# A change to a kernel

A Trainium2 kernel in raw Bass. Each change is traced through the code before it is run; then its result is given, and at the end why.

## The inputs

The reference program's inputs, by name, type and shape:

~~~text
x: float32 [2, 256, 64, 64]
L0_conv_gamma: float32 [256]
L0_conv_beta: float32 [256]
L0_conv_W_in: float32 [1024, 256]
L0_conv_conv_w: float32 [512, 1, 4]
L0_conv_conv_b: float32 [512]
L0_conv_W_xp: float32 [48, 512]
L0_conv_W_dt: float32 [512, 16]
L0_conv_b_dt: float32 [512]
L0_conv_A_log: float32 [512, 16]
L0_conv_D: float32 [512]
L0_conv_W_out: float32 [256, 512]
L0_conv_W1: float32 [1024, 256]
L0_conv_b1: float32 [1024]
L0_conv_W2: float32 [256, 1024]
L0_conv_b2: float32 [256]
L0_ffn_W_gat: float32 [256, 16]
L0_ffn_att_src: float32 [4, 4]
L0_ffn_att_dst: float32 [4, 4]
L0_ffn_b_gat: float32 [16]
L0_ffn_ln_gamma: float32 [16]
L0_ffn_ln_beta: float32 [16]
L0_ffn_W1: float32 [4, 256, 512]
L0_ffn_b1: float32 [4, 512]
L0_ffn_W2: float32 [4, 512, 256]
L0_ffn_b2: float32 [4, 256]
L0_ffn_edge_index: int32 [2, 1048576]
L1_conv_weight: float32 [256, 256, 3, 3]
L1_conv_bias: float32 [256]
L1_conv_mask: float32 [256, 256, 6, 6]
L1_ffn_W_gat: float32 [256, 16]
L1_ffn_att_src: float32 [4, 4]
L1_ffn_att_dst: float32 [4, 4]
L1_ffn_b_gat: float32 [16]
L1_ffn_ln_gamma: float32 [16]
L1_ffn_ln_beta: float32 [16]
L1_ffn_W1: float32 [4, 256, 512]
L1_ffn_b1: float32 [4, 512]
L1_ffn_W2: float32 [4, 512, 256]
L1_ffn_b2: float32 [4, 256]
L1_ffn_edge_index: int32 [2, 1048576]
~~~

## The kernel

This version passes the check below. Parts that the changes do not touch are left out, as marked.

~~~python
from contextlib import ExitStack
import numpy as np
import concourse.bass as bass
from concourse import mybir
F32 = mybir.dt.float32
BF16 = mybir.dt.bfloat16
I32 = mybir.dt.int32
U32 = mybir.dt.uint32
ALU = mybir.AluOpType
ACT = mybir.ActivationFunctionType
AX = mybir.AxisListType
P = 128
B, C, HW = 2, 256, 64
L = HW * HW
M = B * L
KB = C // P
T = 512
# ... lines 18 to 28 left out
    def sb(self, name, shape, dt=F32):
        return self.ctx.enter_context(self.nc.sbuf_tensor(f"{self.name}_{name}", shape, dt))
    def ps(self, name, shape, dt=F32):
        return self.ctx.enter_context(self.nc.psum_tensor(f"{self.name}_{name}", shape, dt))
    def sem(self, name):
        s = self.nc.alloc_semaphore(name=f"{self.name}_{name}")
        self.sems.append(s)
        return s
# ... lines 37 to 64 left out
        sb, ps, sem = ph.sb, ph.ps, ph.sem
# ... lines 66 to 76 left out
        ones_mean, ident = sb("ones_mean", [P, P]), sb("ident", [P, P])
        d_diag = sb("d_diag", [P, HM, P])
        eps, one = sb("eps", [P, 1]), sb("one", [P, 1])
        xt, xc, y2, res = (sb(n, [P, KB, T]) for n in ("xt", "xc", "y2", "res"))
        yn = sb("yn", [P, B, KB, T])
        xm = sb("xm", [P, MB, T + 3])
        sq, ea = xm[:, 0:KB, 0:T], xm[:, :, 0:T]
# ... lines 84 to 93 left out
        bank = ps("bank", [P, 8, T])
        B_BANK, DBU, Y_BANK, TURN = 0, 2, 4, 6
        weights_in, a_exp, consts, dd_s, rows_out = (sem(n) for n in ("weights_in", "a_exp", "consts", "dd", "rows_out"))
        x_in_s, res_in, x_stored, out_free = sem("x_in"), sem("res_in"), sem("x_stored"), sem("out_free")
        mean, cent, sqd, var, lns, rst, nrm, yn_s = (sem(n) for n in ("mean", "cent", "sqd", "var", "lns", "rst", "nrm", "yn"))
# ... lines 99 to 119 left out
                def load(q, i, b):
                    if not is_first(q):
                        sp.wait_ge(cent, q)
                    sp.dma_start(xt[:], x_in[b].rearrange("(k p) t -> p k t", p=P)[:, :, bass.ds(i * T, T)]).then_inc(x_in_s, 16)
# ... lines 124 to 143 left out
                def load_residual(i, b):
                    sp.dma_start(res[:], x_in[b].rearrange("(k p) t -> p k t", p=P)[:, :, bass.ds(i * T, T)]).then_inc(res_in, 16)
# ... lines 146 to 231 left out
                def mean_of(q):
                    pe.wait_ge(x_in_s, 16 * q + 16)
                    if not is_first(q):
                        pe.wait_ge(relu_s, MB * q)
                    if not is_early(q):
                        pe.wait_ge(x1_s, KB * (q - 1))
                    for kb in range(KB):
                        mm = pe.matmul(bank[:, TURN], ones_mean[:], xt[:, kb], start=kb == 0, stop=kb == KB - 1)
                    mm.then_inc(mean, 1)
                def var_of(q):
                    pe.wait_ge(sqd, q + 1)
                    for kb in range(KB):
                        mm = pe.matmul(bank[:, TURN], ones_mean[:], sq[:, kb], start=kb == 0, stop=kb == KB - 1)
                    mm.then_inc(var, 1)
# ... lines 246 to 393 left out
                def square(q):
                    act.wait_ge(cent, q + 1)
                    if not is_first(q):
                        act.wait_ge(dt_s, q)
                    act.activation(sq, xc[:], ACT.Square).then_inc(sqd, 1)
                def root(q):
                    act.wait_ge(var, q + 1)
                    act.activation(bank[:, TURN], bank[:, TURN], ACT.Ln, bias=eps[:], scale=SCALE_BOTH).then_inc(lns, 1)
                    act.wait_ge(lns, q + 1)
                    act.activation(bank[:, TURN], bank[:, TURN], ACT.Exp, scale=-0.5).then_inc(rst, 1)
# ... lines 404 to 537 left out
                def centre(q):
                    dve.wait_ge(mean, q + 1)
                    if not is_first(q):
                        dve.wait_ge(yn_s, KB * q)
                    dve.tensor_tensor(xc[:], xt[:], bcast(bank[:, TURN], KB), ALU.subtract).then_inc(cent, 1)
# ... lines 543 to 618 left out
NB = M // P
HEADS, EXPERTS = 4, 4
HC = HEADS * EXPERTS
# ... lines 622 to 626 left out
SUB = T // P
# ... lines 628 to 640 left out
class Graph:
    def __init__(self, nc, ctx, name):
        def sb(n, shape, dt=F32):
            return ctx.enter_context(nc.sbuf_tensor(f"{name}_{n}", shape, dt))
        self.h = sb("h", [P, NB, TW])
        self.a_dst = sb("a_dst", [P, NB, HEADS])
        self.top = sb("top", [P, HEADS])
        self.last = sb("last", [P, TW])
        self.count = sb("count", [P, NB])
# ... lines 650 to 656 left out
        self.tn = nc.dram_tensor(f"{name}_tn", (B, C, L), F32, kind="Internal").ap()
def rows(ap, n=P):
# ... lines 659 to 662 left out
        sb, ps, sem = ph.sb, ph.ps, ph.sem
        w_gat = sb("w_gat", [P, KB, HC])
        att = sb("att", [P, 2, HC])
        ones_mean, eps = sb("ones_mean", [P, P]), sb("eps", [P, 1])
        xt, xc, sq, tn = (sb(n, [P, B, KB, T]) for n in ("xt", "xc", "sq", "tn"))
        lnv, rstd = sb("lnv", [P, T]), sb("rstd", [P, B, T])
        prod, part_top = sb("prod", [P, 2, SUB, HC]), sb("part_top", [P, HEADS])
# ... lines 670 to 675 left out
        weights_in, consts, free = (sem(n) for n in ("weights_in", "consts", "free"))
        x_loaded, stored = [sem("x_loaded0"), sem("x_loaded1")], [sem("stored0"), sem("stored1")]
        mean, cent, sqd, var, lns, rst, tn_s = (sem(n) for n in ("mean", "cent", "sqd", "var", "lns", "rst", "tn"))
        hp_s, h_s, prod_s, a_s, top_s, all_top, tabled, last_s = (sem(n) for n in ("hp", "h", "prod", "a", "top", "all_top", "tabled", "last"))
# ... lines 680 to 714 left out
                def mean_of(s, i, b):
                    pe.wait_ge(x_loaded[b], 16 * i + 16)
                    pe.wait_ge(cent, s + 1)
                    for kb in range(KB):
                        mm = pe.matmul(mean_b[:, b], ones_mean[:], xt[:, b, kb], start=kb == 0, stop=kb == KB - 1)
                    mm.then_inc(mean, 1)
# ... lines 721 to 746 left out
                def square(s, b):
                    act.wait_ge(cent, s + 3)
                    act.wait_ge(var, s + 1)
                    act.activation(sq[:, b], xc[:, b], ACT.Square).then_inc(sqd, 1)
# ... lines 751 to 768 left out
                def centre(s, b):
                    dve.wait_ge(mean, s + 1)
                    dve.wait_ge(tn_s, s + 1)
                    dve.wait_ge(sqd, s + 1)
                    dve.tensor_tensor(xc[:, b], xt[:, b], bcast(mean_b[:, b], KB), ALU.subtract).then_inc(cent, 1)
# ... lines 774 to 877 left out
     field_s, ff_s, him_s, rows_s, dsts_s, logit_s, lrelu_s, diff_s, weight_s, val_s, lo_s, rhs_s, sum_s, agg_s) = sems
    with ExitStack() as ctx:
        def sb(n, shape, dt=F32):
            return ctx.enter_context(nc.sbuf_tensor(f"{name}_{n}", shape, dt))
# ... lines 882 to 901 left out
        bank = ps("bank", [P, 3, 512])
# ... lines 903 to 1032 left out
        sb, ps, sem = ph.sb, ph.ps, ph.sem
# ... lines 1034 to 1058 left out
        rows_s = [sem("rows0"), sem("rows1")]
# ... lines 1060 to 1062 left out
        weights_in = sem("weights_in")
# ... lines 1064 to 1265 left out
def experts_phase(nc, name, w, g, x_in, x_out):
    with Phase(nc, name) as ph:
        sb, ps, sem = ph.sb, ph.ps, ph.sem
# ... lines 1269 to 1272 left out
        tmp, last_far, a = (sb(n, [P, NB, HC]) for n in ("tmp", "last_far", "a"))
        ahead = sb("ahead", [P, NB, EXPERTS, EXPERTS])
        mu, var, m1 = sb("mu", [P, NB]), sb("var", [P, NB]), sb("m1", [P, NB])
        eps = sb("eps", [P, 1])
        loaded, eps_s, diag, logit_s, lrelu_s, diff_s, exp_s = (
            sem(n) for n in ("loaded", "eps", "diag", "logit", "lrelu", "diff", "exp"))
        shift_s, far_s, last_far_s, own_s, den_s, sum_s, agg_s = (sem(n) for n in ("shift", "farc", "last_far", "own", "den", "sum", "agg"))
# ... lines 1280 to 1291 left out
        tn, xt, xo = (sb(n, [P, 2, KB, T]) for n in ("tn", "xt", "xo"))
# ... lines 1293 to 1298 left out
        consts = sem("consts")
        in_s, stored = [sem("in0"), sem("in1")], [sem("stored0"), sem("stored1")]
        free, gt_s, up_s, hid_s, down_s, bias_s, acc_s, turn_s, out_s = (
            sem(n) for n in ("free", "gt", "up", "hid", "down", "bias", "acc", "turn", "out"))
        E_ = EXPERTS
        with nc.Block() as block:
            @block.sync
            def _(sp):
                for t, n in ((b_gat, "b_gat"), (ln_g, "ln_gamma"), (ln_b, "ln_beta")):
                    sp.dma_start(t[:], rows(w[n])).then_inc(loaded, 16)
                with sp.Fori(0, TI) as i:
                    for b in range(B):
                        s = i * B + b
                        at = bass.ds(i * T, T)
# ... lines 1313 to 1316 left out
            def _(pool):
                pool.memset(ident[:], 0.0).then_inc(consts, 1)
                pool.wait_ge(consts, 1)
                pool.affine_select(out=ident[:], in_=ident[:], compare_op=ALU.not_equal, fill=1.0, base=0,
                                   pattern=[[-1, P]], channel_multiplier=1).then_inc(consts, 1)
# ... lines 1322 to 1334 left out
            def _(pe):
                pe.wait_ge(consts, 2)
                with pe.Fori(0, TI) as i:
                    for b in range(B):
                        s = i * B + b
                        pe.wait_ge(in_s[b], 32 * i + 32)
                        for e in range(E_ + 1):
# ... lines 1342 to 1347 left out
                            if e > 0:
                                pe.wait_ge(hid_s, FEB * (E_ * s + e) + FEB)
                                for sub in range(SUB):
                                    n = SUB * (E_ * s + e - 1) + sub
                                    pe.wait_ge(acc_s, n - 1 + SUB)
                                    half = down[:, sub % 2, 0]
# ... lines 1354 to 1363 left out
            def _(act):
# ... lines 1365 to 1385 left out
            def _(dve):
# ... lines 1387 to 1435 left out
                dve.tensor_tensor(s4[:], s4[:], col(var[:]).to_broadcast([P, NB, EXPERTS]), ALU.mult).then_inc(s4_s, 1)
# ... lines 1437 to 1442 left out
                for k in range(EXPERTS):
                    for j0, j1, op in ((0, k, ALU.is_ge), (k + 1, EXPERTS, ALU.is_gt)):
                        if j1 > j0:
                            dve.tensor_tensor(ahead[:, :, k, j0:j1], s4[:, :, j0:j1], s4[:, :, k:k + 1].to_broadcast([P, NB, j1 - j0]), op).then_inc(ahead_s, 1)
                    if k == 0:
                        dve.wait_ge(max_s, 1)
                        dve.tensor_tensor(e4[:], s4[:], col(m1[:]).to_broadcast([P, NB, EXPERTS]), ALU.subtract).then_inc(less_s, 1)
# ... lines 1450 to 1459 left out
                dve.tensor_tensor(g.gate[:], e4[:], col(m1[:]).to_broadcast([P, NB, EXPERTS]), ALU.mult).then_inc(gate_s, 1)
                dve.wait_ge(gate_s, 1)
                with dve.Fori(0, TI) as i:
                    for b in range(B):
# ... lines 1464 to 1486 left out
                        dve.tensor_tensor(xo[:, b], turned[:], xt[:, b], ALU.add).then_inc(out_s, 1)
TILE_OUT, TILE_IN, KERNEL = 4, 6, 3
NT = HW // TILE_OUT
TP = TILE_IN * TILE_IN
HALF_T = NT // 2
HALF_R = HW // 2
N_T = HALF_T * NT
ROWS = HALF_R + 2
WIDE = HW + 2
def kernel_points_phase(nc, name, w, points):
    with Phase(nc, name) as ph:
        sb, sem = ph.sb, ph.sem
        k9 = sb("k9", [P, KB, KERNEL, KERNEL, C])
        half = sb("half", [P, TILE_IN, KERNEL, C])
        mask = sb("mask", [P, TILE_IN, TILE_IN, C])
        s0, s1 = sb("s0", [P, TILE_IN, C]), sb("s1", [P, TILE_IN, C])
        one = sb("one", [P, 1])
        loaded, mask_in, step, masked = sem("loaded"), [sem(f"mask_in{k}") for k in range(TILE_IN)], sem("step"), sem("masked")
        one_s, kept = sem("one"), sem("kept")
# ... lines 1506 to 1508 left out
        with nc.Block() as block:
            @block.sync
            def _(sp):
                for kb in range(KB):
                    sp.dma_start(k9[:, kb].rearrange("p i j o -> p (i j o)"), k_d[:, kb]).then_inc(loaded, 16)
                for n, (kb, t) in enumerate(chunks):
                    if kb:
                        sp.wait_ge(masked, n - TILE_IN + 1)
                    sp.dma_start(mask[:, t], mask_d[:, kb, t]).then_inc(mask_in[t], 16)
            @block.gpsimd
            def _(pool):
                pool.memset(one[:], 1.0).then_inc(one_s, 1)
            @block.scalar
            def _(act):
                act.wait_ge(one_s, 1)
                for kb, t in chunks:
                    act.wait_ge(mask_in[t], 16 * kb + 16)
                    act.activation(mask[:, t], mask[:, t], ACT.Identity, scale=-1.0, bias=one[:]).then_inc(kept, 1)
            @block.vector
            def _(dve):
                done = [0]
                def then(ins):
                    ins.then_inc(step, 1)
                    done[0] += 1
                    dve.wait_ge(step, done[0])
                def expand(w0, w1, w2, out, n):
# ... lines 1535 to 1538 left out
                    for k, op in ((1, ALU.add), (2, ALU.subtract)):
                        then(dve.tensor_tensor(b, a, w1, op))
                        then(dve.tensor_scalar(out(k), b, -1.0 / 6, None, ALU.mult))
                    then(dve.scalar_tensor_tensor(out=a, in0=w0, scalar=0.25, in1=w2, op0=ALU.mult, op1=ALU.add))
                    for k, f in ((3, 0.5), (4, -0.5)):
                        then(dve.scalar_tensor_tensor(out=b, in0=w1, scalar=f, in1=a, op0=ALU.mult, op1=ALU.add))
                        then(dve.tensor_scalar(out(k), b, 1.0 / 6, None, ALU.mult))
                dve.wait_ge(loaded, 16 * KB)
                for kb in range(KB):
                    expand(k9[:, kb, 0], k9[:, kb, 1], k9[:, kb, 2], lambda t: half[:, t], KERNEL)
                    expand(half[:, :, 0], half[:, :, 1], half[:, :, 2], lambda u: points[:, kb, u], TILE_IN)
                    for t in range(TILE_IN):
                        n = kb * TILE_IN + t
                        dve.wait_ge(kept, n + 1)
                        dve.tensor_tensor(points[:, kb, :, t], points[:, kb, :, t], mask[:, t], ALU.mult).then_inc(masked, 1)
                dve.wait_ge(masked, KB * TILE_IN)
# ... lines 1555 to 1784 stand in the diff
        with nc.sbuf_tensor(f"{name}_near_key", [P, EC + PICKS], F32) as near_key, nc.sbuf_tensor(f"{name}_far_key", [P, EC], F32) as far_key:
            features_phase(nc, f"{name}_features", w, g, x_in, near_key, far_key)
            edges_phase(nc, f"{name}_edges", w, g, near_key, far_key)
            rest_passes(nc, f"{name}_rest", g, near_key, far_key, rest_sems)
        experts_phase(nc, f"{name}_experts", w, g, x_in, x_out)
def build(nc, a, out):
    x1, x2, x3 = (nc.dram_tensor(n, (B, C, L), F32, kind="Internal").ap() for n in ("x1", "x2", "x3"))
    rest_sems = [nc.alloc_semaphore(name=f"rest_{n}") for n in REST_SEMS]
    def layer(prefix):
        return {k[len(prefix):]: v for k, v in a.items() if k.startswith(prefix)}
    mamba_phase(nc, layer("L0_conv_"), a["x"], x1)
    graph_experts(nc, "g0", layer("L0_ffn_"), x1, x2, rest_sems)
    conv = layer("L1_conv_")
    with nc.sbuf_tensor("points", [P, KB, TILE_IN, TILE_IN, C], F32) as points:
        kernel_points_phase(nc, "kernels", conv, points)
# ... lines 1800 to 1824 left out
~~~

## The check

Each version is built for the chip and then run in the instruction-level simulator with its race detector on. The run must end, and the outputs must be finite and agree with the reference within bounds. A version can fail by a data race, a semaphore race, a deadlock, NaN or inf, wrong values, a read of memory that it has not written, or a refusal by the build. The simulator fills memory that was never written with NaN and refuses most reads of bytes that still belong to an earlier tile. The race detector takes semaphore waits and drains, with what follows from them, as order. Queue order serves between TensorE's matmuls and transposes, except in the row-tile case below; on another engine it does not order a compute instruction's write after an earlier compute instruction's read, whatever the distance. It also counts as data races, when nothing orders them, two engines on one PSUM bank and 32-partition quadrant, reads included; two matmuls from different row tiles of one tiling mode into one bank and quadrant; and two Pool instructions in which different Q7 cores both read or both write the same 16 partitions, the cores being counted from each operand's start partition. A wait on an engine's compute instruction covers its earlier compute instructions. Most reads of SBUF or PSUM bytes last written under another tensor's name are refused, padding included.

## Change 1, to the kernel above

~~~diff
--- before.py
+++ after.py
@@ -1555,230 +1555,418 @@
 def winograd_phase(nc, name, w, points, x_in, x_out):
     with Phase(nc, name) as ph:
         sb, ps, sem = ph.sb, ph.ps, ph.sem
-        ones_mean, eps, bias = sb("ones_mean", [P, P]), sb("eps", [P, 1]), sb("bias", [P, KB])
-        v = sb("v", [P, KB, ROWS, WIDE])
-        xt, sq = sb("xt", [P, 2, KB, T]), sb("sq", [P, KB, T])
-        r = sb("r", [P, TILE_IN, HALF_T, WIDE])
-        pts = sb("pts", [P, KB, TILE_IN, TILE_IN, N_T])
+        same, other = sb("same", [P, P]), sb("other", [P, P])
+        eps, bias = sb("eps", [P, 1]), sb("bias", [P, KB])
+        PHASE, RUN = TILE_OUT, NT + 1
+        SPAN, G3 = PHASE * RUN - 1, TILE_IN // 2
+        v = sb("v", [P, KB, ROWS, PHASE, RUN])
+        xt, sq, rstd = sb("xt", [P, 2, KB, T]), sb("sq", [P, KB, T]), sb("rstd", [P, 2, T])
+        xt_e, sq_e, rstd_e = sb("xt_e", [P, KB, HW]), sb("sq_e", [P, KB, HW]), sb("rstd_e", [P, HW])
+        r = sb("r", [P, KB, G3, HALF_T, SPAN])
+        pts = sb("pts", [P, TILE_IN, 2, KB, G3, N_T])
         prod = sb("prod", [P, TILE_IN, TILE_IN, N_T])
         s1 = sb("s1", [P, TILE_OUT, TILE_IN, N_T])
-        rstd = s1[:, :, :, :].rearrange("p a u n -> p (a u n)")
-        y = sb("y", [P, HALF_R, HW])
-        res = sb("res", [P, HALF_R * HW])
-        tmp = [sb(f"tmp{k}", [P, TILE_IN * N_T]) for k in range(2)]
+        y, res = sb("y", [P, HALF_R, HW]), sb("res", [P, HALF_R * HW])
+        tmp = sb("tmp", [P, 2 * TILE_OUT * N_T])
+        spare = s1[:].rearrange("p a u n -> p (a u n)")
         bank = ps("bank", [P, 8, T])
-        G4 = 4
-        n_g = TP // G4
-        consts, weights_in, res_in, stored = (sem(n) for n in ("consts", "weights_in", "res_in", "stored"))
-        x_loaded = [sem("x_loaded0"), sem("x_loaded1")]
-        mean, cent, sqd, var, lns, rst, v_s, clean = (sem(n) for n in ("mean", "cent", "sqd", "var", "lns", "rst", "v", "clean"))
-        rows_s, pts_s, prod_s, copied, out_s, step = (sem(n) for n in ("rows", "pts", "prod", "copied", "out", "step"))
-        pieces = [[(0, 8), (8, 8), (16, 8), (24, 8), (32, 1)], [(31, 1), (32, 8), (40, 8), (48, 8), (56, 8)]]
-        NP_ = len(pieces[0])
-        N_PX = sum(n for _, n in pieces[0]) * HW
-        def piece(s, k):
-            row, n = pieces[s % 2][k]
-            at = row + 1 - (s % 2) * HALF_R
-            begin = sum(m for _, m in pieces[s % 2][:k]) * HW
-            return s * NP_ + k, n * HW, slice(at, at + n), slice(begin, begin + n * HW)
+        RING, EDGE, VAR, CEN = 2, 2, 3, 4
+        N_G = 2 * TILE_IN
+        GN = G3 * N_T
+        consts, weights_in = sem("consts"), sem("weights_in")
+        x_in_s, xe_in, res_in, stored = [sem("x_in0"), sem("x_in1")], sem("xe_in"), sem("res_in"), sem("stored")
+        cen, sqd, var, lns, rst, norm_s = (sem(n) for n in ("cen", "sqd", "var", "lns", "rst", "norm"))
+        cen_e, sqd_e, var_e, lns_e, rst_e, norm_e = (sem(n) for n in ("cen_e", "sqd_e", "var_e", "lns_e", "rst_e", "norm_e"))
+        border_s, rtmp, rows_s, ctmp, pts_s = (sem(n) for n in ("border", "rtmp", "rows", "ctmp", "pts"))
+        prod_s, copied, sum_s, out_s, added = (sem(n) for n in ("prod", "copied", "sum", "out", "added"))
         n_steps = 2 * B
         x_px = x_in.rearrange("b (k p) t -> b p k t", p=P)
         o_px = x_out.rearrange("b (k p) t -> b p k t", p=P)
+        PIECES, PR = 4, T // HW
+        def first_row(s, j):
+            return (s % 2) * HALF_R + j * PR
+        def edge_row(s):
+            return HALF_R if s % 2 == 0 else HALF_R - 1
+        def at_row(s, row):
+            return row + 1 - (s % 2) * HALF_R
+        def edge_bank():
+            return bank[:, EDGE, 0:KB * HW].rearrange("p (k c) -> p k c", k=KB)
+        def edge_var():
+            return bank[:, EDGE, KB * HW:(KB + 1) * HW]
+        def phases(px):
+            return px.rearrange("p (r w q) -> p r q w", q=PHASE, w=NT)
+        def copies_until(n, g):
+            return (N_G + 2) * n + g + 1 + (2 if g > 0 else 0)
         with nc.Block() as block:
             @block.sync
             def _(sp):
+                def load_edge(s):
+                    if s:
+                        sp.wait_ge(cen_e, s)
+                    row = edge_row(s)
+                    sp.dma_start(xt_e[:], x_px[s // 2, :, :, row * HW:(row + 1) * HW]).then_inc(xe_in, 16)
+                def load(s, j):
+                    q = PIECES * s + j
+                    if q > 1:
+                        sp.wait_ge(cen, q - 1)
+                    row = first_row(s, j)
+                    sp.dma_start(xt[:, q % 2], x_px[s // 2, :, :, row * HW:(row + PR) * HW]).then_inc(x_in_s[q % 2], 16)
+                def load_residual(s, ob):
+                    n = KB * s + ob
+                    if n:
+                        sp.wait_ge(stored, 16 * n)
+                    sp.dma_start(res[:], x_px[s // 2, :, ob, (s % 2) * HALF_R * HW:(s % 2 + 1) * HALF_R * HW]).then_inc(res_in, 16)
+                load(0, 0)
+                load(0, 1)
+                load_edge(0)
                 with nc.allow_non_contiguous_dma(reason="a short vector"):
                     sp.dma_start(bias[:], w["bias"].rearrange("(k p) -> p k", p=P)).then_inc(weights_in, 16)
-                def load(s):
-                    for k, (row, n) in enumerate(pieces[s % 2]):
-                        q = s * NP_ + k
-                        if q > 1:
-                            sp.wait_ge(cent, q - 1)
-                        sp.dma_start(xt[:, q % 2, :, 0:n * HW], x_px[s // 2, :, :, row * HW:(row + n) * HW]).then_inc(x_loaded[q % 2], 16)
-                load(0)
+                load(0, 2)
+                load(0, 3)
                 for s in range(n_steps):
-                    b, h = s // 2, s % 2
+                    load_residual(s, 0)
                     if s + 1 < n_steps:
-                        load(s + 1)
-                    for ob in range(KB):
-                        if s or ob:
-                            sp.wait_ge(out_s, KB * s + ob)
-                        sp.dma_start(res[:], x_px[b, :, ob, h * HALF_R * HW:(h + 1) * HALF_R * HW]).then_inc(res_in, 16)
+                        load(s + 1, 0)
+                        load(s + 1, 1)
+                        load_edge(s + 1)
+                        load(s + 1, 2)
+                        load(s + 1, 3)
+                    load_residual(s, 1)
             @block.gpsimd
             def _(pool):
-                pool.memset(ones_mean[:], 1.0 / C).then_inc(consts, 1)
+                pool.memset(same[:], -1.0 / C).then_inc(consts, 1)
+                pool.memset(other[:], -1.0 / C).then_inc(consts, 1)
                 pool.memset(eps[:], 1e-6).then_inc(consts, 1)
                 pool.memset(v[:], 0.0).then_inc(consts, 1)
+                pool.wait_ge(consts, 4)
+                pool.affine_select(out=same[:], in_=same[:], compare_op=ALU.not_equal, fill=1.0 - 1.0 / C, base=0,
+                                   pattern=[[-1, P]], channel_multiplier=1).then_inc(consts, 1)
                 for s in range(n_steps):
                     b, h = s // 2, s % 2
                     for ob in range(KB):
-                        pool.wait_ge(out_s, KB * s + ob + 1)
-                        pool.dma_start(o_px[b, :, ob, h * HALF_R * HW:(h + 1) * HALF_R * HW],
-                                       y[:].rearrange("p r c -> p (r c)")).then_inc(stored, 16)
+                        n = KB * s + ob
+                        pool.wait_ge(out_s, 10 * (n + 1))
+                        pool.wait_ge(res_in, 16 * (n + 1))
+                        pool.tensor_tensor(res[:], y[:].rearrange("p r c -> p (r c)"), res[:], ALU.add).then_inc(added, 1)
+                        pool.wait_ge(added, n + 1)
+                        pool.dma_start(o_px[b, :, ob, h * HALF_R * HW:(h + 1) * HALF_R * HW], res[:]).then_inc(stored, 16)
                 pool.wait_ge(stored, 16 * KB * n_steps)
             @block.tensor
             def _(pe):
-                def mean_of(s, k):
-                    q, w_, _, _ = piece(s, k)
-                    pe.wait_ge(x_loaded[q % 2], 16 * (q // 2) + 16)
+                def centre(out, x):
+                    for kb in range(KB):
+                        for k in range(KB):
+                            mm = pe.matmul(out[:, kb].rearrange("p (r q w) -> p r q w", q=PHASE, w=NT), (same if k == kb else other)[:], phases(x[:, k]), start=k == 0, stop=k == KB - 1)
+                    return mm
+                def minus_square_mean(out, sq_):
+                    for kb in range(KB):
+                        mm = pe.matmul(out, other[:], sq_[:, kb], start=kb == 0, stop=kb == KB - 1)
+                    return mm
+                def centre_of(s, j):
+                    q = PIECES * s + j
+                    pe.wait_ge(x_in_s[q % 2], 16 * (q // 2) + 16)
+                    if q > 1:
+                        pe.wait_ge(norm_s, q - 1)
+                    at = CEN + KB * (q % 2)
+                    centre(bank[:, at:at + KB, :], xt[:, q % 2]).then_inc(cen, 1)
+                def var_of(s, j):
+                    q = PIECES * s + j
+                    pe.wait_ge(sqd, q + 1)
                     if q:
-                        pe.wait_ge(cent, q)
-                    for kb in range(KB):
-                        mm = pe.matmul(bank[:, 6, 0:w_], ones_mean[:], xt[:, q % 2, kb, 0:w_], start=kb == 0, stop=kb == KB - 1)
-                    mm.then_inc(mean, 1)
-                def statistics(s, beside):
-                    mean_of(s, 0)
-                    for k in range(NP_):
-                        q, w_, _, _ = piece(s, k)
-                        beside(2 * k)
-                        if k + 1 < NP_:
-                            mean_of(s, k + 1)
-                        pe.wait_ge(sqd, q + 1)
-                        if q:
-                            pe.wait_ge(lns, q)
-                        for kb in range(KB):
-                            mm = pe.matmul(bank[:, 7, 0:w_], ones_mean[:], sq[:, kb, 0:w_], start=kb == 0, stop=kb == KB - 1)
-                        mm.then_inc(var, 1)
-                        beside(2 * k + 1)
-                def products(s, ob, groups):
-                    pe.wait_ge(pts_s, 12 * KB * (s + 1))
-                    for gr in groups:
-                        c = (s * KB + ob) * n_g + gr
-                        if c >= 6:
-                            pe.wait_ge(copied, c - 5)
-                        for j in range(G4):
-                            u, t = divmod(gr * G4 + j, TILE_IN)
+                        pe.wait_ge(lns, q)
+                    minus_square_mean(bank[:, VAR, :], sq).then_inc(var, 1)
+                def edge_of(s):
+                    pe.wait_ge(xe_in, 16 * (s + 1))
+                    if s:
+                        pe.wait_ge(norm_e, s)
+                    centre(edge_bank(), xt_e).then_inc(cen_e, 1)
+                def edge_var_of(s):
+                    pe.wait_ge(sqd_e, s + 1)
+                    minus_square_mean(edge_var(), sq_e).then_inc(var_e, 1)
+                def products(s, ob, half, us):
+                    pe.wait_ge(pts_s, TILE_IN * (2 * s + half + 1))
+                    n = KB * s + ob
+                    for u in us:
+                        c = N_G * n + half * TILE_IN + u
+                        if c >= RING:
+                            pe.wait_ge(copied, copies_until((c - RING) // N_G, (c - RING) % N_G))
+                        for j in range(G3):
+                            t = half * G3 + j
                             for kb in range(KB):
-                                mm = pe.matmul(bank[:, c % 6, j * N_T:(j + 1) * N_T], points[:, kb, u, t, ob * P:(ob + 1) * P],
-                                               pts[:, kb, u, t], start=kb == 0, stop=kb == KB - 1)
+                                mm = pe.matmul(bank[:, c % RING, j * N_T:(j + 1) * N_T], points[:, kb, u, t, ob * P:(ob + 1) * P],
+                                               pts[:, u, half, kb, j], start=kb == 0, stop=kb == KB - 1)
                         mm.then_inc(prod_s, 1)
-                pe.wait_ge(consts, 3)
-                statistics(0, lambda gr: None)
+                def first_pieces(s):
+                    edge_of(s)
+                    centre_of(s, 0)
+                    centre_of(s, 1)
+                    edge_var_of(s)
+                    var_of(s, 0)
+                    var_of(s, 1)
+                pe.wait_ge(consts, 5)
+                first_pieces(0)
+                centre_of(0, 2)
+                centre_of(0, 3)
+                var_of(0, 2)
+                var_of(0, 3)
                 for s in range(n_steps):
                     if s + 1 < n_steps:
-                        statistics(s + 1, lambda gr: products(s, 0, range(gr, min(gr + 1, n_g))))
+                        first_pieces(s + 1)
+                        products(s, 0, 0, range(0, 3))
+                        centre_of(s + 1, 2)
+                        products(s, 0, 0, range(3, 5))
+                        centre_of(s + 1, 3)
+                        products(s, 0, 0, range(5, 6))
+                        var_of(s + 1, 2)
+                        var_of(s + 1, 3)
                     else:
-                        products(s, 0, range(n_g))
-                    products(s, 1, range(n_g))
+                        products(s, 0, 0, range(6))
+                    products(s, 0, 1, range(6))
+                    products(s, 1, 0, range(6))
+                    products(s, 1, 1, range(6))
             @block.scalar
             def _(act):
-                flat = prod[:].rearrange("p u t n -> p (u t n)")
-                def statistics(s, beside):
-                    if s > 1:
-                        act.wait_ge(out_s, KB * (s - 1))
-                    for k in range(NP_):
-                        q, w_, at, px = piece(s, k)
-                        act.wait_ge(cent, q + 1)
-                        act.activation(sq[:, :, 0:w_].rearrange("p k (r c) -> p k r c", c=HW), v[:, :, at, 1:1 + HW], ACT.Square).then_inc(sqd, 1)
-                        beside(2 * k)
-                        act.wait_ge(var, q + 1)
-                        act.activation(rstd[:, px], bank[:, 7, 0:w_], ACT.Ln, bias=eps[:]).then_inc(lns, 1)
-                        beside(2 * k + 1)
-                    act.wait_ge(lns, NP_ * (s + 1))
-                    act.activation(rstd[:, 0:N_PX], rstd[:, 0:N_PX], ACT.Exp, scale=-0.5).then_inc(rst, 1)
-                def copies(s, ob, groups):
-                    if s or ob:
-                        act.wait_ge(out_s, KB * s + ob)
-                    for gr in groups:
-                        c = (s * KB + ob) * n_g + gr
+                def square(s, j):
+                    q = PIECES * s + j
+                    at = CEN + KB * (q % 2)
+                    act.wait_ge(cen, q + 1)
+                    if q:
+                        act.wait_ge(var, q)
+                    act.activation(sq[:], bank[:, at:at + KB, :], ACT.Square).then_inc(sqd, 1)
+                def log(s, j):
+                    q = PIECES * s + j
+                    act.wait_ge(var, q + 1)
+                    if q > 1:
+                        act.wait_ge(norm_s, q - 1)
+                    act.activation(rstd[:, q % 2], bank[:, VAR, :], ACT.Ln, bias=eps[:], scale=-1.0).then_inc(lns, 1)
+                def root(s, j):
+                    q = PIECES * s + j
+                    act.wait_ge(lns, q + 1)
+                    act.activation(rstd[:, q % 2], rstd[:, q % 2], ACT.Exp, scale=-0.5).then_inc(rst, 1)
+                def edge_square(s):
+                    act.wait_ge(cen_e, s + 1)
+                    if s:
+                        act.wait_ge(var_e, s)
+                    act.activation(sq_e[:], edge_bank(), ACT.Square).then_inc(sqd_e, 1)
+                def edge_log(s):
+                    act.wait_ge(var_e, s + 1)
+                    if s:
+                        act.wait_ge(norm_e, s)
+                    act.activation(rstd_e[:], edge_var(), ACT.Ln, bias=eps[:], scale=-1.0).then_inc(lns_e, 1)
+                def edge_root(s):
+                    act.wait_ge(lns_e, s + 1)
+                    act.activation(rstd_e[:], rstd_e[:], ACT.Exp, scale=-0.5).then_inc(rst_e, 1)
+                def first_pieces(s):
+                    edge_square(s)
+                    square(s, 0)
+                    edge_log(s)
+                    log(s, 0)
+                    square(s, 1)
+                    log(s, 1)
+                    edge_root(s)
+                    root(s, 0)
+                    root(s, 1)
+                def copies(s, ob, half, us):
+                    n = KB * s + ob
+                    if n:
+                        act.wait_ge(sum_s, 10 * n)
+                    for u in us:
+                        c = N_G * n + half * TILE_IN + u
                         act.wait_ge(prod_s, c + 1)
-                        act.copy(flat[:, gr * G4 * N_T:(gr + 1) * G4 * N_T], bank[:, c % 6]).then_inc(copied, 1)
-                act.wait_ge(consts, 3)
-                statistics(0, lambda gr: None)
+                        ready = bank[:, c % RING, 0:GN].rearrange("p (t n) -> p t n", n=N_T)
+                        kept = prod[:, u, half * G3:(half + 1) * G3]
+                        if half == 0 and u == 1:
+                            act.copy(kept[:, 0], ready[:, 0]).then_inc(copied, 1)
+                            act.activation(kept[:, 1], ready[:, 1], ACT.Identity, bias=bias[:, ob:ob + 1]).then_inc(copied, 1)
+                            act.copy(kept[:, 2], ready[:, 2]).then_inc(copied, 1)
+                        else:
+                            act.copy(kept, ready).then_inc(copied, 1)
+                act.wait_ge(consts, 5)
+                act.wait_ge(weights_in, 16)
+                first_pieces(0)
+                square(0, 2)
+                log(0, 2)
+                square(0, 3)
+                log(0, 3)
+                root(0, 2)
+                root(0, 3)
                 for s in range(n_steps):
                     if s + 1 < n_steps:
-                        statistics(s + 1, lambda gr: copies(s, 0, range(gr, min(gr + 1, n_g))))
+                        first_pieces(s + 1)
+                        copies(s, 0, 0, range(0, 3))
+                        square(s + 1, 2)
+                        copies(s, 0, 0, range(3, 6))
+                        log(s + 1, 2)
+                        square(s + 1, 3)
+                        log(s + 1, 3)
+                        root(s + 1, 2)
+                        root(s + 1, 3)
                     else:
-                        copies(s, 0, range(n_g))
-                    copies(s, 1, range(n_g))
+                        copies(s, 0, 0, range(6))
+                    copies(s, 0, 1, range(6))
+                    copies(s, 1, 0, range(6))
+                    copies(s, 1, 1, range(6))
             @block.vector
             def _(dve):
-                dve.wait_ge(consts, 3)
-                dve.wait_ge(weights_in, 16)
-                done = [0]
-                def then(ins):
-                    ins.then_inc(step, 1)
-                    done[0] += 1
-                    dve.wait_ge(step, done[0])
-                def input_points(d, out, a, b, last):
-                    then(dve.scalar_tensor_tensor(out=a, in0=d(2), scalar=-4.0, in1=d(4), op0=ALU.mult, op1=ALU.add))
-                    then(dve.scalar_tensor_tensor(out=b, in0=d(1), scalar=-4.0, in1=d(3), op0=ALU.mult, op1=ALU.add))
-                    dve.tensor_tensor(out(1), a, b, ALU.add).then_inc(last, 1)
-                    dve.tensor_tensor(out(2), a, b, ALU.subtract).then_inc(last, 1)
-                    dve.wait_ge(last, marks[last] + 2)
-                    then(dve.tensor_tensor(a, d(4), d(2), ALU.subtract))
-                    then(dve.tensor_tensor(b, d(3), d(1), ALU.subtract))
-                    dve.scalar_tensor_tensor(out=out(3), in0=b, scalar=2.0, in1=a, op0=ALU.mult, op1=ALU.add).then_inc(last, 1)
-                    dve.scalar_tensor_tensor(out=out(4), in0=b, scalar=-2.0, in1=a, op0=ALU.mult, op1=ALU.add).then_inc(last, 1)
-                    dve.wait_ge(last, marks[last] + 4)
-                    then(dve.scalar_tensor_tensor(out=a, in0=d(2), scalar=-5.0, in1=d(4), op0=ALU.mult, op1=ALU.add))
-                    then(dve.scalar_tensor_tensor(out=b, in0=d(3), scalar=-5.0, in1=d(5), op0=ALU.mult, op1=ALU.add))
-                    dve.scalar_tensor_tensor(out=out(0), in0=d(0), scalar=4.0, in1=a, op0=ALU.mult, op1=ALU.add).then_inc(last, 1)
-                    dve.scalar_tensor_tensor(out=out(5), in0=d(1), scalar=4.0, in1=b, op0=ALU.mult, op1=ALU.add).then_inc(last, 1)
-                    marks[last] += 6
-                    dve.wait_ge(last, marks[last])
-                def output_rows(m, out, a, b):
-                    then(dve.tensor_tensor(a, m(1), m(2), ALU.add))
-                    then(dve.tensor_tensor(b, m(3), m(4), ALU.add))
-                    then(dve.tensor_tensor(out(0), a, b, ALU.add))
-                    then(dve.tensor_tensor(out(0), out(0), m(0), ALU.add))
-                    then(dve.tensor_scalar(b, b, 4.0, None, ALU.mult))
-                    then(dve.tensor_tensor(out(2), a, b, ALU.add))
-                    then(dve.tensor_tensor(a, m(1), m(2), ALU.subtract))
-                    then(dve.tensor_tensor(b, m(3), m(4), ALU.subtract))
-                    then(dve.tensor_scalar(b, b, 2.0, None, ALU.mult))
-                    then(dve.tensor_tensor(out(1), a, b, ALU.add))
-                    then(dve.tensor_tensor(a, a, m(5), ALU.add))
-                    then(dve.tensor_scalar(b, b, 4.0, None, ALU.mult))
-                    then(dve.tensor_tensor(out(3), a, b, ALU.add))
-                marks = {rows_s: 0, pts_s: 0}
-                def norm(s):
-                    h = s % 2
+                count = {s: 0 for s in (border_s, rtmp, rows_s, ctmp, pts_s, sum_s, out_s)}
+                def mark(ins, s):
+                    ins.then_inc(s, 1)
+                    count[s] += 1
+                def wait_all(s):
+                    dve.wait_ge(s, count[s])
+                def normalise(s, j):
+                    q = PIECES * s + j
+                    at, row = CEN + KB * (q % 2), at_row(s, first_row(s, j))
+                    dve.wait_ge(rst, q + 1)
+                    out = v[:, :, row:row + PR, :, 0:NT].rearrange("p k r q w -> p k (r q) w")
+                    centred = bank[:, at:at + KB, :].rearrange("p k (r w) -> p k r w", w=NT)
+                    scale = rstd[:, q % 2].rearrange("p (o r w) -> p o r w", o=1, w=NT).to_broadcast([P, KB, T // NT, NT])
+                    dve.tensor_tensor(out, centred, scale, ALU.mult).then_inc(norm_s, 1)
+                def normalise_edge(s):
+                    row = at_row(s, edge_row(s))
+                    border = 0 if s % 2 == 0 else ROWS - 1
                     if s:
-                        border = 0 if h == 0 else ROWS - 1
-                        then(dve.memset(v[:, :, border, :], 0.0))
-                    for k in range(NP_):
-                        q, w_, at, px = piece(s, k)
-                        dve.wait_ge(mean, q + 1)
-                        dve.wait_ge(x_loaded[q % 2], 16 * (q // 2) + 16)
+                        mark(dve.memset(v[:, :, border], 0.0), border_s)
+                    dve.wait_ge(rst_e, s + 1)
+                    centred = edge_bank().rearrange("p k (q w) -> p k q w", w=NT)
+                    scale = rstd_e[:].rearrange("p (o q w) -> p o q w", o=1, w=NT).to_broadcast([P, KB, PHASE, NT])
+                    dve.tensor_tensor(v[:, :, row, :, 0:NT], centred, scale, ALU.mult).then_inc(norm_e, 1)
+                def row_points(s, half):
+                    def d(i):
+                        return v[:, :, i:i + TILE_OUT * (HALF_T - 1) + 1:TILE_OUT].rearrange("p k r q w -> p k r (q w)")[:, :, :, 0:SPAN]
+                    n = KB * HALF_T * SPAN
+                    a, b = (spare[:, k * n:(k + 1) * n].rearrange("p (k r c) -> p k r c", k=KB, c=SPAN) for k in range(2))
+                    def out(t):
+                        return r[:, :, t - half * G3]
+                    if half == 0:
+                        dve.wait_ge(norm_s, PIECES * (s + 1))
+                        dve.wait_ge(norm_e, s + 1)
+                        wait_all(border_s)
+                    wait_all(pts_s)
+                    def scaled(out_, x, f, y_, s):
                         for kb in range(KB):
-                            centred = dve.tensor_tensor(v[:, kb, at, 1:1 + HW], xt[:, q % 2, kb, 0:w_].rearrange("p (r c) -> p r c", c=HW),
-                                                   bank[:, 6, 0:w_].rearrange("p (r c) -> p r c", c=HW), ALU.subtract)
-                            if kb == KB - 1:
-                                centred.then_inc(cent, 1)
-                    dve.wait_ge(cent, NP_ * (s + 1))
-                    dve.wait_ge(rst, s + 1)
-                    top = 1 if h == 0 else 0
-                    inner = v[:, :, top:top + N_PX // HW, 1:1 + HW]
-                    for kb in range(KB):
-                        dve.tensor_tensor(inner[:, kb], inner[:, kb], rstd[:, 0:N_PX].rearrange("p (r c) -> p r c", c=HW), ALU.mult).then_inc(v_s, 1)
-                    dve.wait_ge(v_s, KB * (s + 1))
-                norm(0)
+                            mark(dve.scalar_tensor_tensor(out=out_[:, kb], in0=x[:, kb], scalar=f, in1=y_[:, kb], op0=ALU.mult, op1=ALU.add), s)
+                    if half == 0:
+                        scaled(a, d(2), -4.0, d(4), rtmp)
+                        scaled(b, d(1), -4.0, d(3), rtmp)
+                        wait_all(rtmp)
+                        mark(dve.tensor_tensor(out(1), a, b, ALU.add), rows_s)
+                        mark(dve.tensor_tensor(out(2), a, b, ALU.subtract), rows_s)
+                        wait_all(rows_s)
+                        scaled(a, d(2), -5.0, d(4), rtmp)
+                        wait_all(rtmp)
+                        scaled(out(0), d(0), 4.0, a, rows_s)
+                    else:
+                        mark(dve.tensor_tensor(a, d(4), d(2), ALU.subtract), rtmp)
+                        mark(dve.tensor_tensor(b, d(3), d(1), ALU.subtract), rtmp)
+                        wait_all(rtmp)
+                        scaled(out(3), b, 2.0, a, rows_s)
+                        scaled(out(4), b, -2.0, a, rows_s)
+                        wait_all(rows_s)
+                        scaled(a, d(3), -5.0, d(5), rtmp)
+                        wait_all(rtmp)
+                        scaled(out(5), d(1), 4.0, a, rows_s)
+                def column_points(s, half):
+                    rr = r[:].rearrange("p k t h c -> p (k t h) c")
+                    def d(j):
+                        at = ((PHASE - 1) * RUN - 1, 0, RUN, 2 * RUN)[j % PHASE] + j // PHASE
+                        return rr[:, :, at:at + NT]
+                    def out(u):
+                        return pts[:, u, half].rearrange("p k t (h w) -> p (k t h) w", w=NT)
+                    n = KB * G3 * N_T
+                    a, b, e, f = (spare[:, k * n:(k + 1) * n].rearrange("p (r w) -> p r w", w=NT) for k in range(4))
+                    wait_all(rows_s)
+                    wait_all(pts_s)
+                    wait_all(out_s)
+                    mark(dve.scalar_tensor_tensor(out=a, in0=d(2), scalar=-4.0, in1=d(4), op0=ALU.mult, op1=ALU.add), ctmp)
+                    mark(dve.scalar_tensor_tensor(out=b, in0=d(1), scalar=-4.0, in1=d(3), op0=ALU.mult, op1=ALU.add), ctmp)
+                    mark(dve.tensor_tensor(e, d(4), d(2), ALU.subtract), ctmp)
+                    mark(dve.tensor_tensor(f, d(3), d(1), ALU.subtract), ctmp)
+                    dve.wait_ge(ctmp, count[ctmp] - 2)
+                    mark(dve.tensor_tensor(out(1), a, b, ALU.add), pts_s)
+                    mark(dve.tensor_tensor(out(2), a, b, ALU.subtract), pts_s)
+                    wait_all(ctmp)
+                    mark(dve.scalar_tensor_tensor(out=out(3), in0=f, scalar=2.0, in1=e, op0=ALU.mult, op1=ALU.add), pts_s)
+                    mark(dve.scalar_tensor_tensor(out=out(4), in0=f, scalar=-2.0, in1=e, op0=ALU.mult, op1=ALU.add), pts_s)
+                    dve.wait_ge(pts_s, count[pts_s] - 2)
+                    mark(dve.scalar_tensor_tensor(out=a, in0=d(2), scalar=-5.0, in1=d(4), op0=ALU.mult, op1=ALU.add), ctmp)
+                    mark(dve.scalar_tensor_tensor(out=b, in0=d(3), scalar=-5.0, in1=d(5), op0=ALU.mult, op1=ALU.add), ctmp)
+                    wait_all(ctmp)
+                    mark(dve.scalar_tensor_tensor(out=out(0), in0=d(0), scalar=4.0, in1=a, op0=ALU.mult, op1=ALU.add), pts_s)
+                    mark(dve.scalar_tensor_tensor(out=out(5), in0=d(1), scalar=4.0, in1=b, op0=ALU.mult, op1=ALU.add), pts_s)
+                def sum_rows(s, ob):
+                    diff = tmp[:, 0:TILE_IN * N_T].rearrange("p (u n) -> p u n", n=N_T)
+                    def m(t):
+                        return prod[:, :, t]
+                    def out(p):
+                        return s1[:, p]
+                    dve.wait_ge(copied, copies_until(KB * s + ob, N_G - 1))
+                    wait_all(out_s)
+                    wait_all(rows_s)
+                    wait_all(pts_s)
+                    mark(dve.tensor_tensor(out(1), m(1), m(2), ALU.add), sum_s)
+                    mark(dve.tensor_tensor(out(3), m(3), m(4), ALU.add), sum_s)
+                    mark(dve.tensor_tensor(diff, m(3), m(4), ALU.subtract), sum_s)
+                    dve.wait_ge(sum_s, count[sum_s] - 1)
+                    mark(dve.tensor_tensor(out(0), out(1), out(3), ALU.add), sum_s)
+                    mark(dve.scalar_tensor_tensor(out=out(2), in0=out(3), scalar=4.0, in1=out(1), op0=ALU.mult, op1=ALU.add), sum_s)
+                    wait_all(sum_s)
+                    mark(dve.tensor_tensor(out(1), m(1), m(2), ALU.subtract), sum_s)
+                    mark(dve.tensor_tensor(out(0), out(0), m(0), ALU.add), sum_s)
+                    dve.wait_ge(sum_s, count[sum_s] - 1)
+                    mark(dve.scalar_tensor_tensor(out=out(3), in0=diff, scalar=8.0, in1=out(1), op0=ALU.mult, op1=ALU.add), sum_s)
+                    wait_all(sum_s)
+                    mark(dve.tensor_tensor(out(3), out(3), m(5), ALU.add), sum_s)
+                    mark(dve.scalar_tensor_tensor(out=out(1), in0=diff, scalar=2.0, in1=out(1), op0=ALU.mult, op1=ALU.add), sum_s)
+                def sum_columns(s, ob):
+                    n = TILE_OUT * N_T
+                    a, b = (tmp[:, k * n:(k + 1) * n].rearrange("p (h a c) -> p h a c", a=TILE_OUT, c=NT) for k in range(2))
+                    yv = y[:].rearrange("p (h a) (c q) -> p h a c q", a=TILE_OUT, q=TILE_OUT)
+                    def m(u):
+                        return s1[:, :, u].rearrange("p a (h c) -> p h a c", c=NT)
+                    def out(q):
+                        return yv[:, :, :, :, q]
+                    wait_all(sum_s)
+                    mark(dve.tensor_tensor(a, m(1), m(2), ALU.add), out_s)
+                    mark(dve.tensor_tensor(b, m(3), m(4), ALU.add), out_s)
+                    wait_all(out_s)
+                    mark(dve.tensor_tensor(m(0), a, m(0), ALU.add), out_s)
+                    if s or ob:
+                        dve.wait_ge(added, KB * s + ob)
+                    mark(dve.scalar_tensor_tensor(out=out(2), in0=b, scalar=4.0, in1=a, op0=ALU.mult, op1=ALU.add), out_s)
+                    dve.wait_ge(out_s, count[out_s] - 1)
+                    mark(dve.tensor_tensor(out(0), b, m(0), ALU.add), out_s)
+                    wait_all(out_s)
+                    mark(dve.tensor_tensor(a, m(1), m(2), ALU.subtract), out_s)
+                    mark(dve.tensor_tensor(b, m(3), m(4), ALU.subtract), out_s)
+                    wait_all(out_s)
+                    mark(dve.scalar_tensor_tensor(out=out(1), in0=b, scalar=2.0, in1=a, op0=ALU.mult, op1=ALU.add), out_s)
+                    wait_all(out_s)
+                    mark(dve.tensor_tensor(a, a, m(5), ALU.add), out_s)
+                    wait_all(out_s)
+                    mark(dve.scalar_tensor_tensor(out=out(3), in0=b, scalar=8.0, in1=a, op0=ALU.mult, op1=ALU.add), out_s)
+                dve.wait_ge(consts, 5)
+                normalise_edge(0)
+                for j in range(PIECES):
+                    normalise(0, j)
+                row_points(0, 0)
                 for s in range(n_steps):
-                    for kb in range(KB):
-                        n1, n2 = HALF_T * WIDE, TILE_IN * N_T
-                        ta, tb = (t[:, 0:n1].rearrange("p (r c) -> p r c", c=WIDE) for t in tmp)
-                        input_points(lambda i: v[:, kb, i:i + TILE_OUT * (HALF_T - 1) + 1:TILE_OUT, :], lambda t: r[:, t], ta, tb, rows_s)
-                        ta, tb = (t[:, 0:n2].rearrange("p (r c) -> p r c", c=NT) for t in tmp)
-                        rr = r[:].rearrange("p t h c -> p (t h) c")
-                        pp = pts[:, kb].rearrange("p u t (h c) -> p u (t h) c", c=NT)
-                        input_points(lambda j: rr[:, :, j:j + TILE_OUT * (NT - 1) + 1:TILE_OUT], lambda u: pp[:, u], ta, tb, pts_s)
-                        dve.sem_inc(pts_s, 6)
-                        marks[pts_s] += 6
+                    column_points(s, 0)
+                    row_points(s, 1)
                     if s + 1 < n_steps:
-                        norm(s + 1)
+                        wait_all(rows_s)
+                        normalise_edge(s + 1)
+                        normalise(s + 1, 0)
+                        normalise(s + 1, 1)
+                    column_points(s, 1)
+                    if s + 1 < n_steps:
+                        normalise(s + 1, 2)
+                        normalise(s + 1, 3)
+                        row_points(s + 1, 0)
                     for ob in range(KB):
-                        dve.wait_ge(copied, ((s * KB) + ob + 1) * n_g)
-                        ta, tb = (t[:, 0:TILE_IN * N_T].rearrange("p (u n) -> p u n", n=N_T) for t in tmp)
-                        output_rows(lambda t: prod[:, :, t], lambda p: s1[:, p], ta, tb)
-                        if s or ob:
-                            dve.wait_ge(stored, 16 * (KB * s + ob))
-                        ta, tb = (t[:, 0:TILE_OUT * N_T].rearrange("p (q h c) -> p q h c", q=TILE_OUT, c=NT) for t in tmp)
-                        yv = y[:].rearrange("p (h a) (c q) -> p a h c q", a=TILE_OUT, q=TILE_OUT)
-                        output_rows(lambda u: s1[:, :, u].rearrange("p a (h c) -> p a h c", c=NT), lambda q: yv[:, :, :, :, q], ta, tb)
-                        dve.wait_ge(res_in, 16 * (KB * s + ob) + 16)
-                        dve.scalar_tensor_tensor(out=y[:].rearrange("p r c -> p (r c)"), in0=y[:].rearrange("p r c -> p (r c)"),
-                                                 scalar=bias[:, ob:ob + 1], in1=res[:], op0=ALU.add, op1=ALU.add).then_inc(out_s, 1)
+                        sum_rows(s, ob)
+                        sum_columns(s, ob)
+                wait_all(out_s)
 def graph_experts(nc, name, w, x_in, x_out, rest_sems):
     with ExitStack() as ctx:
         g = Graph(nc, ctx, name)
~~~

### Trace

1. Hunks in order.
- Tensors: `same`, `other` replace `ones_mean`. `v` becomes [P,2,34,4,17]. `rstd`, `xt_e`, `sq_e`, `rstd_e` are new. `r` is [P,2,3,8,67], `pts` [P,6,2,2,3,128], `tmp` 1024 floats; `spare` aliases `s1`.
- Banks: ring 0-1, edge 2, variance 3, centred 4-7. The semaphores are renamed.
- SP: edge load, four pieces per step, residual gated by `stored`.
- Pool: builds `same`, adds the residual in place in `res`, stores it.
- PE: centres by matmul, negative square mean, products of three points per bank.
- ACT: squares from PSUM, Ln with scale -1, copies with bias in one element.
- DVE: `normalise`, `row_points`, `column_points`, `sum_rows`, `sum_columns`.

2. Space in bytes per partition. `points` 73728, `v` 18496, `xt` 8192, `sq` 4096, `rstd` 4096, edge tensors 512+512+256, `r` 12864, `pts` 36864, `prod` 18432, `s1` 12288, `y` and `res` 16384, `tmp` 4096, matrices 1024, `eps` and `bias` 12. Total 211852. The Trainium skill on SBUF leaves about 208 KiB after the descriptor scratch, so about 1,000 remain. Rounding the two tiny tensors to 32 bytes costs 52. Whether lines 1800 to 1824 keep anything else live is not printed.

3. Layout of `v`. Does `d(j)` in `column_points` hit the right pixels? Pixel x=4w+q is at flat q*17+w. j=0 needs 4c-1: at=3*17-1=50; c=0 reads flat 50, which is q=2, w=16, a zero pad. j=1,2,3 give 0, 17, 34. j=4 gives 51..66, inside SPAN 67. j=5 gives 1..16, where 16 is a pad. `normalise` writes only `0:NT`, and the border memset writes zeros, so pads stay 0 and their linear combinations in `r` are 0.

4. Rows. s=0: pixel rows 0..31 go to 1..32, edge 32 to 33, border 0 is zero. s=1: rows 32..63 go to 1..32, edge 31 to 0, border 33 is cleared. `d(5)` reads rows 5,9..33, the last valid one.

5. Statistics values. `same` has 1-1/256 on the diagonal and -1/256 elsewhere; with `other` for the other block the matmuls give x-mean. `other` times squares gives -variance, and `scale=-1.0, bias=eps` restores it. The pixel order (r q w) is shared by bank, `sq` and `rstd`, as `phases` puts it there. Output and moving shapes are both [128,8,4,16], 512 columns, one bank.

6. Written bits. `edge_var` starts a group in bank 2 while centred edge values are there. The Trainium skill's PSUM page says the start clears bits, not data, and both centre groups have finished accumulating, so they survive. The product groups in one bank are likewise sequential.

7. Bank sharing. Centre q writes 4-5 or 6-7 after `norm_s >= q-1`, i.e. after normalise q-2. For q=6 this is 5, met by normalise(1,0). DVE reads after `rst`, which follows the ACT square. Bank 3: `var_of` waits `lns >= q`, the previous log. Bank 2: edge write waits `norm_e >= s`; edge square, edge variance, edge log and DVE read form a chain. No pair is loose.

8. Buffers. `xt[q%2]` reload waits `cen >= q-1`; `sq` waits `var >= q`; `rstd[q%2]` waits `norm_s >= q-1`; the edge copies wait `cen_e`, `var_e`, `norm_e`. Each parity load semaphore has only one DMA in flight, so no partial counts mix.

9. Product ring. One step n makes 12 groups and 14 copy increments. `copies_until(0,0)`=1, (0,1)=4, (0,11)=14, (1,0)=15. For c=2 PE waits 1; for c=3, 4, covering the three-part copy; for c=12, g=10 gives 13. These agree with the increments in `copies`.

10. `prod` reuse: `copies` waits `sum_s >= 10*n`. Marks in `sum_rows`: 3, 2, 2, 1, 2 = 10. Marks in `sum_columns`: 2, 1, 1, 1, 2, 1, 1, 1 = 10, as Pool waits for. `pts` gets 6 marks per half, matching `TILE_IN * (2*s+half+1)`.

11. Could `column_points(1,0)` overwrite `pts` while PE still reads it? DVE has first waited `copied >= 28` in `sum_rows(0,1)`, each copy follows `prod_s`, so all 24 groups of s=0 are complete.

12. `spare`. `row_points` uses 2*1072=2144 of 3072 floats, `column_points` 4*768=3072. Before `row_points`, `wait_all(pts_s)` ends column readers; before `column_points`, `rows_s`, `pts_s`, `out_s` are waited; before `sum_rows`, all three as well. Inside, `a` is reused only after `wait_all(rows_s)` or `count[pts_s] - 2`; the last two marks there read `e` and `f`, not `a` or `b`. `wait_all(rows_s)` precedes the new border memset, so `v` is free of readers.

13. Sums on DVE. `count[sum_s] - 1` before `out(0)` covers out(1), out(3); `diff` is used only after a full wait. out(1) is rewritten after all its readers. Coefficients come out as m1-m2+2(m3-m4) and m1-m2+8(m3-m4)+m5. In the columns, m(0) is read back after `count[out_s] - 1`, which is its own mark. `tmp` passes from `diff` to `a`, `b` after `wait_all(sum_s)`.

14. Bias goes into the product at u=1, t=1. Point 1 has coefficient 1 in all four outputs on both axes, so each output gains bias once, with column `ob`. ACT waited `weights_in`.

15. Output. DVE writes `y` after `added >= n`; Pool's add waits 10(n+1) and `res_in`, its DMA waits `added`; SP reloads `res` after `stored >= 16*n`. Both Pool operands are in SBUF and start at partition 0.

16. Deadlock, s=0. PE centre(1,2) needs normalise(1,0), which needs root(1,0); ACT does that in `first_pieces(1)` before any copy. Normalise(1,2) needs root(1,2) after log(1,3); PE reaches `var_of` after group 5, whose ring wait is group 3, copied before log(1,2). In SP, `load_residual(1,0)` waits for store 1 before load(2,0); sums of s=0 need neither. At s=3 the loads stop and both sides take `range(6)`.

17. Operand shapes. The widest DVE patterns, `normalise` [2,32,16] and `d(4)` [2,8,67], have three free dimensions on `tensor_tensor`. Each `scalar_tensor_tensor` has at most two after merging: y's (h a) merges at step 64. PSUM is one input only in `normalise`.

18. Weighing. No fault was found. The riskiest access is `spare` shared by five routines, closed by `wait_all(pts_s)` in `row_points` and the three waits opening `column_points` and `sum_rows`. What remains is the thin space margin of about 1,000 bytes and dimension limits. The forecast is a pass.

Verdict before the run: it passes the check (chance of passing: 82 in 100).

### Result

The version passed the check. It also gave the right result on a Trainium2 chip.

## Why change 1 passed

A near version failed with a data race:

~~~text
PsumBankConflict: PSUM bank conflict (core 0): DVE READ(winograd_bank) and the earlier PE WRITE(winograd_bank) both use PSUM bank 0, partitions 0-31, and nothing orders them: the earlier instruction is PE instruction #6304 and engine DVE is only synchronized with PE instructions through #6298.
Prior Instruction I-17394 :  PE Matmult out=[dt.float32@winograd_bank_set+256:[[4096, 128], [1, 128]]] in=[dt.float32@winograd_pts_set+640:[[9216, 128], [1, 128]], dt.float32@points_set+9728:[[18432, 128], [1, 128]]] start_tensor_calc=False stop_tensor_calc=True tile_size=(128, 128) tile_position=(0, 0)  update:S[winograd_prod]++1
[cut]
~~~

From that version to this one (the hunks that bear on the fault; one other is left out):

~~~diff
--- before.py
+++ after.py
@@ -1571,5 +1571,5 @@
         spare = s1[:].rearrange("p a u n -> p (a u n)")
         bank = ps("bank", [P, 8, T])
-        RING, VAR, CEN = 3, 3, 4
+        RING, EDGE, VAR, CEN = 2, 2, 3, 4
         N_G = 2 * TILE_IN
         GN = G3 * N_T
@@ -1590,4 +1590,8 @@
         def at_row(s, row):
             return row + 1 - (s % 2) * HALF_R
+        def edge_bank():
+            return bank[:, EDGE, 0:KB * HW].rearrange("p (k c) -> p k c", k=KB)
+        def edge_var():
+            return bank[:, EDGE, KB * HW:(KB + 1) * HW]
         def phases(px):
             return px.rearrange("p (r w q) -> p r q w", q=PHASE, w=NT)
@@ -1676,8 +1680,8 @@
                     if s:
                         pe.wait_ge(norm_e, s)
-                    centre(bank[:, 0:KB, GN:GN + HW], xt_e).then_inc(cen_e, 1)
+                    centre(edge_bank(), xt_e).then_inc(cen_e, 1)
                 def edge_var_of(s):
                     pe.wait_ge(sqd_e, s + 1)
-                    minus_square_mean(bank[:, 2, GN:GN + HW], sq_e).then_inc(var_e, 1)
+                    minus_square_mean(edge_var(), sq_e).then_inc(var_e, 1)
                 def products(s, ob, half, us):
                     pe.wait_ge(pts_s, TILE_IN * (2 * s + half + 1))
@@ -1744,10 +1748,10 @@
                     if s:
                         act.wait_ge(var_e, s)
-                    act.activation(sq_e[:], bank[:, 0:KB, GN:GN + HW], ACT.Square).then_inc(sqd_e, 1)
+                    act.activation(sq_e[:], edge_bank(), ACT.Square).then_inc(sqd_e, 1)
                 def edge_log(s):
                     act.wait_ge(var_e, s + 1)
                     if s:
                         act.wait_ge(norm_e, s)
-                    act.activation(rstd_e[:], bank[:, 2, GN:GN + HW], ACT.Ln, bias=eps[:], scale=-1.0).then_inc(lns_e, 1)
+                    act.activation(rstd_e[:], edge_var(), ACT.Ln, bias=eps[:], scale=-1.0).then_inc(lns_e, 1)
                 def edge_root(s):
                     act.wait_ge(lns_e, s + 1)
@@ -1825,5 +1829,5 @@
                         mark(dve.memset(v[:, :, border], 0.0), border_s)
                     dve.wait_ge(rst_e, s + 1)
-                    centred = bank[:, 0:KB, GN:GN + HW].rearrange("p k (q w) -> p k q w", w=NT)
+                    centred = edge_bank().rearrange("p k (q w) -> p k q w", w=NT)
                     scale = rstd_e[:].rearrange("p (o q w) -> p o q w", o=1, w=NT).to_broadcast([P, KB, PHASE, NT])
                     dve.tensor_tensor(v[:, :, row, :, 0:NT], centred, scale, ALU.mult).then_inc(norm_e, 1)
~~~

The easiest break is the edge row's PSUM storage. In `first_pieces(s + 1)`, PE centres the edge and then goes on to `products(s, 0, 0, ...)`. DVE reads the edge only in `normalise_edge(s + 1)`, after `row_points(s, 1)`. The products wait on `pts_s` and `copied`, and neither covers that read.

`RING, EDGE, VAR, CEN = 2, 2, 3, 4` keeps it right. With `c % RING`, products use banks 0 and 1, and `edge_bank()` and `edge_var()` use bank 2. Within bank 2, `cen_e`, `sqd_e`, `var_e`, `lns_e`, `rst_e` and `norm_e` chain every access.

The near version had `RING, VAR, CEN = 3, 3, 4` and kept the edge in the ring's spare columns, `bank[:, 0:KB, GN:GN + HW]`. The message names a DVE read and PE #6304 on bank 0. The PE output offset 256, `pts` offset 640 and `points` offset 9728 decode to u=0, t=2, kb=1, ob=0. DVE's only read of bank 0 there is `normalise_edge`; the message does not give the trip. The columns are disjoint (product 256 to 383, edge 384 to 447), but the rule is by bank and quadrant. It comes from the message and from the Trainium skill's PSUM page, which reports a hardware error for it. The near version's chip behaviour is not run.

The trace in hindsight. The forecast was right. Steps 1, 7 and 9 decide it: ring in banks 0 and 1, edge in bank 2 under its own chain, ring reuse gated by `copied`. Step 7 does not spell out that products never enter bank 2; it follows from step 1. Step 18 ranked `spare` as the riskiest access, while the near version broke on the edge bank.

Two details of the trace are false, and neither touches the verdict. Step 18 counts five routines on `spare`; the code has four: `row_points`, `column_points`, `sum_rows` and `sum_columns`. Step 17 names only `normalise` as taking a PSUM input, but `normalise_edge` takes one too, through `edge_bank()`; it is again a single PSUM input.

Recounted and agreeing: 211852 bytes, 10 and 10 marks, 14 copy increments per output block, the wait of 28, and 3072 floats of `spare`. Step 2 rested partly on left-out lines for other live tensors. The result settles its space doubt and step 18's doubt about dimension limits.

To carry over. When data waiting for a late reader is parked in unused columns of a PSUM bank, check every other engine's access to that bank and quadrant between write and last read. Disjoint columns do not separate them; a semaphore or a different bank does.
